# A change to a kernel

A Trainium2 kernel in raw Bass. Each change is traced through the code before it is run; then its result is given, and at the end why.

## The inputs

From the reference program:

~~~python
kernel_name = 'mk_gnn_preln_d2_gnn_r64_388e84'
~~~

The reference program's inputs, by name, type and shape:

~~~text
x: float32 [50000, 256]
src: int32 [12500]
dst: int32 [12500]
edge_attr_64: float32 [12500, 64]
edge_weight: float32 [12500]
L0_gnn_ln_g: float32 [256]
L0_gnn_ln_b: float32 [256]
L0_gnn_Wq: float32 [256, 256]
L0_gnn_bq: float32 [256]
L0_gnn_Wk: float32 [256, 256]
L0_gnn_bk: float32 [256]
L0_gnn_Wv: float32 [256, 256]
L0_gnn_bv: float32 [256]
L0_gnn_Wo: float32 [256, 256]
L0_gnn_bo: float32 [256]
L0_gnn_Wdk: float32 [256, 64]
L0_gnn_bdk: float32 [256]
L0_gnn_Wdv: float32 [256, 64]
L0_gnn_bdv: float32 [256]
L1_gnn_W: float32 [256, 256]
L1_gnn_b: float32 [256]
L1_gnn_W1: float32 [256, 256]
L1_gnn_b1: float32 [256]
L1_gnn_W2: float32 [256, 256]
L1_gnn_b2: float32 [256]
~~~

## The kernel

This version passes the check below. Parts that the changes do not touch are left out, as marked.

~~~python
from contextlib import ExitStack
import concourse.bass as bass
from concourse import mybir
P = 128
D = 256
R = 64
N = 50000
E = 12500
KC = D // P
EC = -(-E // P)
ET = E - (EC - 1) * P
G = 4
GN = G * P
NG = -(-N // GN)
GT = (N - (NG - 1) * GN) // G
COLS = NG * G
ROWS = NG * GN
assert ROWS - N >= P
MESSAGE_STEPS = 11
PAIR_STEPS = 5
NODE_STEPS = 9
EP = EC // 2
FILLS_FIRST = 60
FILLS_STEP = 5
CUTOFF = 5.0
EPS = 1e-5
PI = 3.14159265358979
F32 = mybir.dt.float32
BF16 = mybir.dt.bfloat16
F16 = mybir.dt.float16
I32 = mybir.dt.int32
ALU = mybir.AluOpType
ACT = mybir.ActivationFunctionType
class Step:
    def __init__(self, off, reg=None, unroll=1):
        self.off, self.reg, self.unroll = off, reg, unroll
    def back(self, n):
        return Step(self.off - n, self.reg, self.unroll)
    def within(self, count):
        return self.reg is not None or 0 <= self.off < count
    def past(self, n):
        return self.reg is not None or self.off >= n
    def value(self, add=0, times=1):
        if self.reg is None:
            return (self.off + add) * times
        return self.reg * (self.unroll * times) + (self.off + add) * times
    def slot(self, ring):
        return self.off % ring
    def pair(self):
        return self.off // 2 % 2
    def turns(self, ring, times=16, add=1):
        if self.reg is None:
            return times * (self.off // ring + add)
        return self.reg * (times * (self.unroll // ring)) + times * (self.off // ring + add)
def run_steps(eng, count, depth, unroll, warm, body):
    first = -(-(depth + warm) // unroll)
    last = (count - 1) // unroll
    for s in range(first * unroll):
        body(Step(s))
    with eng.Fori(first, last) as reg:
        for u in range(unroll):
            body(Step(u, reg, unroll))
    for s in range(last * unroll, count + depth):
        body(Step(s))
def build(nc, x, src, dst, edge_attr, edge_weight, ln_g, ln_b, Wq, bq, Wk, bk, Wv, bv, Wo, bo,
          Wdk, bdk, Wdv, bdv, W, b, W1, b1, W2, b2, out):
    ctx = ExitStack()
    with ctx:
        def sb(name, shape, dt=F32):
            return ctx.enter_context(nc.sbuf_tensor(name, shape, dt))
        def ring(name, n, shape, dt=F32):
            return [sb(f"{name}{i}", shape, dt) for i in range(n)]
        def sem(name):
            return ctx.enter_context(nc.semaphore(name))
        def sems(name, n):
            return [sem(f"{name}_{i}") for i in range(n)]
        sums0 = nc.dram_tensor("sums0_dram", (ROWS, D), F32).ap()
        sums1 = nc.dram_tensor("sums1_dram", (ROWS, D), F32).ap()
        table = nc.dram_tensor("table_dram", (P * COLS, 1), F32).ap()
        bank = ctx.enter_context(nc.psum_tensor("bank", [P, 8, 512], F32))
        identity = sb("identity", [P, P])
        before = sb("before", [P, 2 * P])
# ... lines 83 to 107 left out
        def temp(shape, dt=F32):
            return place(early, shape, dt)
# ... lines 110 to 164 left out
        s_fill, s_fill1, s_table = sem("s_fill"), sem("s_fill1"), sem("s_table")
        s_hot, s_hotw, s_hotmm, s_pass = sem("s_hot"), sem("s_hotw"), sem("s_hotmm"), sem("s_pass")
        s_fillrow, s_tab_sb, s_cos, s_zero = sem("s_fillrow"), sem("s_tab_sb"), sem("s_cos"), sem("s_zero")
        s_deg, s_rsq = sem("s_deg"), sem("s_rsq")
        s_endsf, s_turned, s_ready = sem("s_endsf"), sem("s_turned"), sem("s_ready")
        CG = ring("cg_", 3, [P, G, 2 * D])
        fill_b, fill_0 = CG[0][:, 0:2, :], CG[0][:, 2:4, :]
# ... lines 172 to 177 left out
        st = ring("st_", 2, [P, 4, 6])
        mv = ring("mv_", 2, [P, 4, 2])
        ve = ring("ve_", 2, [P, 4, 1])
        rs = ring("rs_", 2, [P, 4, 1])
        nb = ring("nb_", 2, [P, 4, 1])
        zT = ring("zT_", 2, [P, 2 * KC, P])
        aT = ring("aT_", 2, [R + 1, P])
        DS = ring("ds_", 2, [P, 2 * D])
        KD = ring("kd_", 2, [P, D])
# ... lines 187 to 191 left out
        EQ = ring("eq_", 2, [P, P])
        MSG = ring("msg_", 2, [P, D])
        ST = ring("stt_", 2, [P, KC, P])
        UB4 = sb("ub4", [P, 4, D])
        UB = [UB4[:, i, :] for i in range(4)]
# ... lines 197 to 207 left out
        def halved(t, i):
            return t[:, 2 * i:2 * i + 2, :].rearrange("p a d -> p (a d)").rearrange("p (a d) -> p a d", a=4)
# ... lines 210 to 213 left out
        EN = ring("en_", 2, [P, 2, 2 * P])
# ... lines 215 to 219 left out
        n_ic, n_row, n_c0, n_sc = sem("n_ic"), sems("n_row", 2), sems("n_c0", 2), sem("n_sc")
        (n_x1, n_st, n_mv, n_ve, n_rs, n_nb, n_h, n_eq, n_cnt, n_en, n_fst, n_idx, n_U, n_UB) = [
            sem("n_" + n) for n in "x1 st mv ve rs nb h eq cnt en fst idx U UB".split()]
        def part(width):
            return place(late, [P, width])
        X = [part(G * D) for _ in range(4)]
        X1 = [part(G * D) for _ in range(8)]
        H = [part(G * D) for _ in range(2)]
        H1 = [part(G * D) for _ in range(2)]
        AG = [part(G * D) for _ in range(2)]
        hT = [part(KC * GN) for _ in range(2)]
        rT = [part(KC * GN) for _ in range(2)]
        rooms = [t[:, 2 * i:2 * i + 2, :].rearrange("p a d -> p (a d)") for t in CG for i in range(2)]
        S0 = rooms[2:6]
        S1 = rooms[0:2] + [part(G * D) for _ in range(2)]
        b_st = ring("b_st_", 2, [P, 2 * G, 6])
        b_mv = ring("b_mv_", 2, [P, 2 * G, 2])
        b_ve, b_rs, b_nb = (ring(f"b_{n}_", 2, [P, 2 * G, 1]) for n in ("ve", "rs", "nb"))
        g_x, g_s0, g_s1, g_out = sems("g_x", 4), sems("g_s0", 4), sems("g_s1", 4), sems("g_out", 8)
        (g_st, g_mv, g_ve, g_rs, g_rsd, g_nb, g_h, g_xh, g_x1, g_h1, g_ag, g_T, g_hT, g_m1, g_rT, g_m2, g_fin) = [
            sem("g_" + n) for n in "st mv ve rs rsd nb h xh x1 h1 ag T hT m1 rT m2 fin".split()]
        s_end2 = sem("s_end2")
        def pass_on(eng, *waits):
            for s, v in waits:
                eng.wait_ge(s, v)
            if not all(isinstance(v, int) for _, v in waits):
                eng.sem_inc(s_pass)
        block = ctx.enter_context(nc.Block())
        @block.sync
        def _(sp):
            sp.wait_ge(s_zero, 1)
            full = (EC - 1) * P
            for i, t in enumerate((src, dst, edge_weight)):
                to = e_rows[:, i, :] if t.dtype == F32 else e_rows[:, i, :].bitcast(I32)
                sp.dma_start(to[0:EC - 1, :], t[0:full].rearrange("(c p) -> c p", p=P)).then_inc(s_rows, 16)
                sp.dma_start(to[EC - 1:EC, 0:ET], t[full:E].rearrange("(c p) -> c p", c=1)).then_inc(s_rows, 16)
            for i, w in enumerate((Wq, Wk, Wv, Wo, W)):
                sp.dma_start(w_raw[:, i, :, :], w.rearrange("(c p) k -> p c k", p=P)).then_inc(s_ldw, 16)
            for i, w in enumerate((Wdk, Wdv)):
                sp.dma_start(wd_raw[:, i, :, :], w.rearrange("(c p) k -> p c k", p=P)).then_inc(s_ldw, 16)
            sp.dma_start(w1_raw[:, :, :], W1.rearrange("(c p) k -> p c k", p=P)).then_inc(s_ldw, 16)
            sp.dma_start(w2_sb[:, :, :], W2.rearrange("(c p) k -> p c k", p=P)).then_inc(s_ldw, 16)
            with nc.allow_non_contiguous_dma(reason="256 numbers, one a partition"):
                for t, v in ((g_col, ln_g), (b_col, ln_b), (b0_col, b), (b1_col, b1)):
                    sp.dma_start(t[:, :], v.rearrange("(c p) -> p c", p=P)).then_inc(s_ldw, 16)
            for i, v in enumerate((bq, bk, bv, b2)):
                sp.dma_start(rows3[:, i * D:(i + 1) * D],
                             v.rearrange("(a d) -> a d", a=1).broadcast_to([3, D])).then_inc(s_ldw, 16)
            for i, v in enumerate((bdk, bdv)):
                sp.dma_start(wd_t[R:R + 1, i * D:(i + 1) * D], v.rearrange("(a d) -> a d", a=1)).then_inc(s_ldw, 16)
            sp.wait_ge(s_zero, 2)
            rows_b = fill_b.rearrange("p a d -> p (a d)")
            rows_0 = fill_0.rearrange("p a d -> p (a d)")
            for r in range(G):
                sp.dma_start(rows_b[:, r * D:(r + 1) * D],
                             bo.rearrange("(a d) -> a d", a=1).broadcast_to([P, D])).then_inc(s_fillrow, 16)
            def group(t, k, parts=P):
                return t[bass.ds(k.value(0, GN), parts * G), :].rearrange("(p j) d -> p (j d)", j=G)
            sp.wait_ge(s_fillrow, 16 * G)
            for i in range(FILLS_FIRST):
                sp.dma_start(group(sums0, Step(i)), rows_b).then_inc(s_fill, 16)
            sp.wait_ge(s_tab_sb, 1)
            sp.dma_start(table.rearrange("(p c) k -> p (c k)", p=P), dinv[:, :]).then_inc(s_table, 16)
            def load_edges(s):
                k = s
                if k.within(EC):
                    n = k.off if k.reg is None else None
                    rows = ET if n == EC - 1 else P
                    if k.past(4):
                        pass_on(sp, (m_T, k.value(-3)))
                    sp.dma_start(attr[k.slot(4)][0:rows, :],
                                 edge_attr[bass.ds(k.value(0, P), rows), :]).then_inc(m_attr[k.slot(4)], 16)
                    if k.past(4):
                        pass_on(sp, (m_eq, k.value(-3)))
                    sp.dma_start(row_d[k.slot(4)][:, 0:rows],
                                 dst[bass.ds(k.value(0, P), rows)].rearrange("(a e) -> a e", a=1)
                                 .broadcast_to([P, rows])).then_inc(m_row[k.slot(4)], 16)
                    sp.dma_start(group(sums1, k), rows_0).then_inc(s_fill1, 16)
                    if k.reg is None:
                        at0 = FILLS_FIRST + FILLS_STEP * k.off
                        for i in range(at0, min(at0 + FILLS_STEP, NG)):
                            sp.dma_start(group(sums0, Step(i)), rows_b).then_inc(s_fill, 16)
            assert NG == EC and NG - FILLS_FIRST <= 8 * FILLS_STEP
            run_steps(sp, EC, 0, 4, 8, load_edges)
            def load_src(s):
                k = s
                if k.within(EP):
                    rows = E - (EP - 1) * 2 * P if k.reg is None and k.off == EP - 1 else 2 * P
                    if k.past(2):
                        pass_on(sp, (n_eq, k.value(-1)))
                    sp.dma_start(row_s[k.slot(2)][:, 0:rows],
                                 src[bass.ds(k.value(0, 2 * P), rows)].rearrange("(a e) -> a e", a=1)
                                 .broadcast_to([P, rows])).then_inc(n_row[k.slot(2)], 16)
            run_steps(sp, EP, 0, 4, 4, load_src)
            sp.wait_ge(s_end2, 1)
            STORE = NODE_STEPS + 1
            def nodes(s):
                k = s
                if k.within(NG):
                    parts = GT if k.reg is None and k.off == NG - 1 else P
                    if k.past(4):
                        pass_on(sp, (g_xh, k.value(-3)))
                    sp.dma_start(X[k.slot(4)][0:parts, :],
                                 group(x, k, parts)).then_inc(g_x[k.slot(4)], 16)
                    if not k.past(1):
                        sp.wait_ge(n_idx, EP)
                        sp.wait_ge(n_U, EP)
                    if k.past(4):
                        pass_on(sp, (g_x1, k.value(-3)))
                    sp.dma_start(S0[k.slot(4)][0:parts, :], group(sums0, k, parts)).then_inc(g_s0[k.slot(4)], 16)
                k = s.back(2)
                if k.within(NG):
                    parts = GT if k.reg is None and k.off == NG - 1 else P
                    if not k.past(1):
                        sp.wait_ge(n_sc, 32 * EP)
                    if k.past(4):
                        pass_on(sp, (g_ag, k.value(-3)))
                    sp.dma_start(S1[k.slot(4)][0:parts, :], group(sums1, k, parts)).then_inc(g_s1[k.slot(4)], 16)
                k = s.back(STORE)
                if k.within(NG):
                    parts = GT if k.reg is None and k.off == NG - 1 else P
                    pass_on(sp, (g_fin, k.value(1)))
                    sp.dma_start(group(out, k, parts), X1[k.slot(8)][0:parts, :]).then_inc(g_out[k.slot(8)], 16)
            run_steps(sp, NG, STORE + 1, 8, 4, nodes)
            for q in range(8):
                sp.wait_ge(g_out[q], 16 * ((NG - q + 7) // 8))
        @block.gpsimd
        def _(pool):
            c = [0]
            def link(ins):
                c[0] += 1
                ins.then_inc(s_const, 1)
                pool.wait_ge(s_const, c[0])
            link(pool.memset(ones[:, :], 1.0))
            link(pool.memset(before[:, 0:P], 1.0))
            link(pool.affine_select(out=identity[:, :], in_=ones[:, :], compare_op=ALU.is_equal, fill=0.0,
                                    base=0, pattern=[[-1, P]], channel_multiplier=1))
# ... lines 357 to 364 left out
            last_entry = pool.to_reg(P * COLS - 1)
            def inv_sqrt(var, to, ready, done, k):
                width = var.shape[1]
                pool.wait_ge(ready, k.value(1))
                pool.tensor_tensor(to, var, minus_half[:, 0:width].rearrange("p (a b) -> p a b", b=1),
                                   ALU.pow).then_inc(done, 1)
            def scatter_add(sums, idx, rows, done):
                pool.indirect_dma_start(sums, bass.IndirectOffsetOnAxis(idx, 0), rows, None,
                                        bounds_check=last_row, compute_op=ALU.add).then_inc(done, 16)
            def gather(to, table, idx, bound, done):
                pool.indirect_dma_start(to, None, table, bass.IndirectOffsetOnAxis(idx, 0), bounds_check=bound,
                                        oob_is_err=True).then_inc(done, 16)
            def messages(s):
# ... lines 378 to 393 left out
                if k.within(EC):
                    if not k.past(1):
                        pool.wait_ge(s_table, 16)
                    gather(tab_d[pair][:, half, :], table, ib[pair][:, half, 2:3], last_entry, m_tab[pair])
                k = s.back(11)
# ... lines 399 to 406 left out
            run_steps(pool, EC, MESSAGE_STEPS, 4, 4, messages)
            pool.wait_ge(m_sc, 16 * EC)
            def messages2(s):
                k = s
# ... lines 411 to 421 left out
                k = s.back(5)
                if k.within(EP):
                    w = [(n_UB, k.value(1)), (n_idx, k.value(1))]
                    if k.past(1):
                        w.append((n_sc, k.value(0, 32)))
                    else:
                        w.append((s_fill1, 16 * NG))
                    pass_on(pool, *w)
                    for i in range(2):
                        scatter_add(sums1, sidx2[k.slot(4)][:, i:i + 1], UB[2 * k.slot(2) + i], n_sc)
            run_steps(pool, EP, PAIR_STEPS, 4, 4, messages2)
            def nodes(s):
                k = s
                if k.within(NG + 2):
                    inv_sqrt(b_ve[k.slot(2)][:, :, :], b_rs[k.slot(2)][:, :, :], g_ve, g_rs, k)
            run_steps(pool, NG, NODE_STEPS, 8, 4, nodes)
        @block.vector
        def _(dve):
            c = [0]
            def link(ins):
                c[0] += 1
                ins.then_inc(s_dve, 1)
                dve.wait_ge(s_dve, c[0])
            dve.memset(e_rows[:, :, :], 0.0).then_inc(s_zero, 1)
            dve.memset(fill_0, 0.0).then_inc(s_zero, 1)
            link(dve.memset(half_pi[:, :], PI / 2))
            link(dve.memset(ones3[:, :], 1.0))
# ... lines 449 to 490 left out
            link(dve.tensor_scalar(cut[:, :], away[:, :], PI / CUTOFF, None, ALU.mult))
            dve.tensor_scalar(cut[:, :], cut[:, :], PI, None, ALU.min).then_inc(s_cos, 1)
            dve.wait_ge(s_cos, 2)
            link(dve.tensor_scalar(cut[:, :], cut[:, :], 0.5, 0.5, ALU.mult, ALU.add))
# ... lines 495 to 497 left out
            def col(t, k, i=None):
                if i is not None:
                    return t[:, bass.ds(k.value(0), 1), i]
                at0 = t[:, bass.ds(k.value(0), 1)]
                return at0 if len(t.shape) == 2 else at0.rearrange("p a b -> p (a b)")
            def hot(s):
                k = s
                q = k.slot(4)
                if k.past(4):
                    dve.wait_ge(s_hotmm, k.value(-3))
                dve.tensor_scalar(hot_p[q][:, 0, :], iota_p[:, :], col(pkey, k, 1), None, ALU.is_equal)
                dve.tensor_copy(ew_now[q][:, :], ew_part[:, bass.ds(k.value(0), 1), :]
                                .rearrange("p a b -> p (a b)")).then_inc(s_hot, 1)
                dve.tensor_scalar(hot_c[q][:, :], iota_c[:, :], col(ckey, k, 1), None, ALU.is_equal)
                dve.tensor_scalar(hot_p[q][:, 1, :], iota_p[:, :], col(pkey, k, 1), col(ew_part, k, 0),
                                  ALU.is_equal, ALU.mult).then_inc(s_hot, 1)
# ... lines 514 to 541 left out
            def pair_of(t, k, *i):
                return t[(slice(None), bass.ds(k.value(0), 2), *i)]
            def indices(k):
                dve.tensor_copy(ib[k.pair()][:, :, :], pair_of(look, k, slice(None))).then_inc(m_ib, 1)
            def messages(s):
                a, h, t, m, f = s.back(1), s.back(3), s.back(5), s.back(7), s.back(9)
                u, q, v = s.back(1), m.slot(2), s.back(2)
                if v.within(EC + 2):
                    dve.wait_ge(m_rs, v.value(1))
                    dve.scalar_tensor_tensor(nb[v.slot(2)][:, :, :], mv[v.slot(2)][:, :, 0:1], -1.0,
                                             rs[v.slot(2)][:, :, :], ALU.mult, ALU.mult).then_inc(m_nb, 1)
                if m.within(EC):
                    dve.wait_ge(m_qkv, m.value(1))
                    dve.wait_ge(m_ds, m.value(1))
                    dve.tensor_tensor(KD[q][:, :], bank[:, 2 + q, 0:D], DS[q][:, 0:D], ALU.mult).then_inc(m_kd, 1)
                if a.within(EC):
                    dve.wait_ge(m_x[a.slot(4)], a.turns(4, 32))
                    for i in range(2):
                        ins = dve.bn_stats(st[u.slot(2)][:, i, :], X2[a.slot(4)][:, i, :])
# ... lines 561 to 570 left out
                if m.within(EC):
                    dve.wait_ge(m_row[m.slot(4)], m.turns(4))
                    if m.past(2):
                        dve.wait_ge(m_S, m.value(-1))
                    dve.tensor_scalar(EQ[q][:, :], row_d[m.slot(4)][:, :], col(dst_f, m), None,
                                      ALU.is_equal).then_inc(m_eq, 1)
                if u.within(EC + 2):
                    pass_on(dve, (m_st, u.value(1)))
                    for i in [0, 1] * a.within(EC) + [2, 3] * h.within(EC):
                        ins = dve.bn_aggr(mv[u.slot(2)][:, i, :], st[u.slot(2)][:, i, :])
                    ins.then_inc(m_mv, 1)
                if f.within(EC):
                    dve.wait_ge(m_S, f.value(1))
                    dve.tensor_copy(ST[f.slot(2)][:, :, :].rearrange("p k e -> p (k e)"),
                                    bank[:, 5, 0:KC * P]).then_inc(m_ST, 1)
                if u.within(EC + 2):
                    dve.wait_ge(m_mv, u.value(1))
                    dve.tensor_scalar(ve[u.slot(2)][:, :, :], mv[u.slot(2)][:, :, 1:2], EPS, None,
                                      ALU.add).then_inc(m_ve, 1)
# ... lines 590 to 609 left out
                if last:
                    dve.wait_ge(m_fst, f.turns(2, 1))
                    if f.past(4):
                        dve.wait_ge(m_sc, f.value(-3, 16))
                    dve.tensor_scalar(sidx[z][:, :], fst[z][:, :], dump_f[:, 0:1], None, ALU.add).then_inc(m_idx, 1)
                if a.within(EC) and a.slot(2) == 1:
                    dve.wait_ge(m_tab[a.pair()], a.turns(4, 32))
                    dve.tensor_tensor(pair_of(norm, a.back(1)), tab_d[a.pair()][:, :, 0],
                                      pair_of(ew_f, a.back(1)), ALU.mult).then_inc(m_keep, 1)
# ... lines 619 to 623 left out
            def cols(t, k, *i):
                return t[(slice(None), bass.ds(k.value(0, 2), 2), *i)]
            def ends(k):
                dve.tensor_copy(ic[k.slot(2)][:, :], cols(look, k, 0)).then_inc(n_ic, 1)
            ends(Step(0))
            def messages2(s):
                v = s.back(2)
                z = v.slot(2)
                if v.within(EP):
                    dve.wait_ge(n_rs, v.value(1))
                    dve.scalar_tensor_tensor(nb[z][:, 0:2, :], mv[z][:, 0:2, 0:1], -1.0,
                                             rs[z][:, 0:2, :], ALU.mult, ALU.mult).then_inc(n_nb, 1)
                a = s.back(1)
                q = a.slot(2)
                if a.within(EP):
                    dve.wait_ge(n_c0[q], a.turns(2, 32))
                    if a.past(2):
                        dve.wait_ge(n_h, a.value(-1))
                    dve.tensor_tensor(X1e[q], cols(kept, a, slice(None)), C0[q], ALU.add).then_inc(n_x1, 1)
                    dve.wait_ge(n_row[q], a.turns(2))
                    for i in range(2):
                        ins = dve.tensor_scalar(EQ2[q][:, i, :], row_s[q][:, :],
# ... lines 646 to 660 left out
                    dve.wait_ge(n_mv, a.value(1))
                    dve.tensor_scalar(ve[q][:, 0:2, :], mv[q][:, 0:2, 1:2], EPS, None, ALU.add).then_inc(n_ve, 1)
                    if a.past(2):
                        dve.wait_ge(n_U, a.value(-1))
                    for i in range(2):
                        ins = dve.tensor_scalar(EN[q][:, i, :], EQ2[q][:, i, :],
# ... lines 667 to 672 left out
                if k.within(EP):
# ... lines 674 to 676 left out
                    dve.tensor_scalar(sidx2[k.slot(4)][:, :], fst2[k.slot(4)][:, :], dump_f[:, 0:1], None,
                                      ALU.add).then_inc(n_idx, 1)
                k = s.back(-1)
                if k.within(EP):
                    if k.past(2):
                        pass_on(dve, (n_c0[k.slot(2)], k.back(2).turns(2, 32)))
                    ends(k)
            run_steps(dve, EP, PAIR_STEPS, 4, 4, messages2)
            dve.wait_ge(n_x1, EP)
            dve.sem_inc(s_end2)
            for i in range(2):
                link(dve.memset(b_mv[i][:, :, :], 0.0))
            def nodes(s):
                a, v, h = s, s.back(1), s.back(2)
                z = v.slot(2)
                if v.within(NG + 2):
                    r = s.back(3)
                    dve.wait_ge(g_rs, v.value(1))
                    if r.within(NG):
                        dve.tensor_tensor(b_rs[z][:, G:2 * G, 0], b_rs[z][:, G:2 * G, 0],
                                          dinv2[:, bass.ds(r.value(0, G), G)], ALU.mult).then_inc(g_rsd, 1)
                        dve.wait_ge(g_rsd, r.value(1))
                    dve.scalar_tensor_tensor(b_nb[z][:, :, :], b_mv[z][:, :, 0:1], -1.0, b_rs[z][:, :, :],
                                             ALU.mult, ALU.mult).then_inc(g_nb, 1)
                if h.within(NG):
                    dve.wait_ge(g_h, h.value(1))
                    if h.past(8):
                        dve.wait_ge(g_out[h.slot(8)], h.back(8).turns(8))
                    dve.tensor_tensor(X1[h.slot(8)], X[h.slot(4)], H[h.slot(2)], ALU.add).then_inc(g_xh, 1)
                if a.within(NG):
                    dve.wait_ge(g_x[a.slot(4)], a.turns(4))
                    for j in range(G):
                        ins = dve.bn_stats(b_st[a.slot(2)][:, j, :], X[a.slot(4)][:, j * D:(j + 1) * D])
                if h.within(NG):
                    dve.wait_ge(g_xh, h.value(1))
                    dve.wait_ge(g_s0[h.slot(4)], h.turns(4))
                    dve.tensor_tensor(X1[h.slot(8)], X1[h.slot(8)], S0[h.slot(4)], ALU.add).then_inc(g_x1, 1)
                    dve.wait_ge(g_x1, h.value(1))
                    for j in range(G):
                        ins = dve.bn_stats(b_st[a.slot(2)][:, G + j, :], X1[h.slot(8)][:, j * D:(j + 1) * D])
                if a.within(NG + 2):
                    ins.then_inc(g_st, 1)
                    pass_on(dve, (g_st, a.value(1)))
                    for j in list(range(G)) * a.within(NG) + list(range(G, 2 * G)) * h.within(NG):
                        ins = dve.bn_aggr(b_mv[a.slot(2)][:, j, :], b_st[a.slot(2)][:, j, :])
                    ins.then_inc(g_mv, 1)
                    dve.wait_ge(g_mv, a.value(1))
                    dve.tensor_scalar(b_ve[a.slot(2)][:, :, :], b_mv[a.slot(2)][:, :, 1:2], EPS, None,
                                      ALU.add).then_inc(g_ve, 1)
                k = s.back(4)
                if k.within(NG):
                    dve.wait_ge(g_h1, k.value(1))
                    if k.past(2):
                        dve.wait_ge(g_T, k.value(-1))
                    dve.wait_ge(g_s1[k.slot(4)], k.turns(4))
                    for j in range(G):
                        at0 = slice(j * D, (j + 1) * D)
                        ins = dve.scalar_tensor_tensor(AG[k.slot(2)][:, at0], S1[k.slot(4)][:, at0],
                                                       dinv[:, bass.ds(k.value(0, G) + j, 1)],
                                                       H1[k.slot(2)][:, at0], ALU.mult, ALU.add)
                    ins.then_inc(g_ag, 1)
                k = s.back(8)
                if k.within(NG):
                    dve.wait_ge(g_m2, k.value(1))
                    to = 4 + 2 * k.slot(2)
                    dve.tensor_tensor(X1[k.slot(8)], X1[k.slot(8)],
                                      bank[:, to:to + 2, :].rearrange("p a b -> p (a b)"), ALU.add).then_inc(g_fin, 1)
            run_steps(dve, NG, NODE_STEPS, 8, 4, nodes)
        @block.scalar
        def _(act):
            act.wait_ge(s_cos, 1)
            act.wait_ge(s_dve, 1)
            act.activation(cut[:, :], cut[:, :], ACT.Sin, bias=half_pi[:, 0:1], scale=-1.0).then_inc(s_cos, 1)
            for i in range(3):
                act.wait_ge(s_pre_pe, 2 + i)
# ... lines 752 to 761 left out
            def hot(s):
                q = s.slot(4)
                act.wait_ge(s_hot, s.value(0, 2) + 1)
                if s.past(4):
                    act.wait_ge(s_hotmm, s.value(-3))
                for i in (1, 2):
                    ins = act.activation(hot_p[q][:, 1 + i, :], hot_p[q][:, 0, :], ACT.Copy,
                                         scale=ew_now[q][:, i:i + 1])
                ins.then_inc(s_hotw, 1)
# ... lines 771 to 818 left out
            def messages2(s):
                k = s.back(4)
                q = k.slot(2)
                if k.within(EP):
                    act.wait_ge(n_U, k.value(1))
                    if k.past(2):
                        act.wait_ge(n_sc, k.value(-1, 32))
# ... lines 826 to 828 left out
                q = k.slot(2)
                if k.within(EP):
                    act.wait_ge(n_nb, k.value(1))
                    if k.past(2):
                        act.wait_ge(n_U, k.value(-1))
                    for i in range(2):
                        ins = act.activation(H1e[q][:, i, :], X1e[q][:, i, :], ACT.Relu, bias=nb[q][:, i, :],
                                             scale=rs[q][:, i, :])
                    ins.then_inc(n_h, 1)
            run_steps(act, EP, PAIR_STEPS, 4, 4, messages2)
            def nodes(s):
                k = s.back(5)
                if k.within(NG):
                    act.wait_ge(g_T, k.value(1))
                    if k.past(2):
                        act.wait_ge(g_m1, k.value(-1))
                    for c in range(KC):
                        ins = act.activation(hT[k.slot(2)][:, c * GN:(c + 1) * GN], bank[:, c, :], ACT.Copy)
                    ins.then_inc(g_hT, 1)
                k = s.back(3)
                if k.within(NG):
                    act.wait_ge(g_nb, k.value(3))
                    if k.past(2):
                        act.wait_ge(g_ag, k.value(-1))
                    for j in range(G):
                        ins = act.activation(H1[k.slot(2)][:, j * D:(j + 1) * D], X1[k.slot(8)][:, j * D:(j + 1) * D],
                                             ACT.Relu, bias=b_nb[k.slot(2)][:, G + j, :],
                                             scale=b_rs[k.slot(2)][:, G + j, :])
                    ins.then_inc(g_h1, 1)
                k = s.back(1)
                if k.within(NG):
                    act.wait_ge(g_nb, k.value(1))
                    if k.past(2):
                        act.wait_ge(g_xh, k.value(-1))
                    for j in range(G):
                        ins = act.activation(H[k.slot(2)][:, j * D:(j + 1) * D], X[k.slot(4)][:, j * D:(j + 1) * D],
                                             ACT.Relu, bias=b_nb[k.slot(2)][:, j, :], scale=b_rs[k.slot(2)][:, j, :])
                    ins.then_inc(g_h, 1)
                k = s.back(6)
                if k.within(NG):
                    act.wait_ge(g_m1, k.value(1))
                    if k.past(2):
                        act.wait_ge(g_m2, k.value(-1))
                    for c in range(KC):
                        ins = act.activation(rT[k.slot(2)][:, c * GN:(c + 1) * GN], bank[:, 2 + c, :], ACT.Relu,
                                             bias=b01_col[:, c:c + 1])
                    ins.then_inc(g_rT, 1)
            run_steps(act, NG, NODE_STEPS, 8, 4, nodes)
        @block.tensor
        def _(pe):
# ... lines 879 to 885 left out
            pe.wait_ge(s_ldw, 16 * 19)
            def turned(to, w):
                for k in range(KC):
                    for o in range(KC):
                        ins = pe.transpose(bank[:, to, k * D + o * P:k * D + (o + 1) * P],
                                           w[:, o, k * P:(k + 1) * P], identity[:, :])
                ins.then_inc(s_pre_pe, 1)
# ... lines 893 to 901 left out
            def hot(s):
                k = s
                q = k.slot(4)
                first, last = k.reg is None and k.off == 0, k.reg is None and k.off == EC - 1
                for i in range(3):
                    pe.wait_ge(*((s_hot, k.value(1, 2)) if i == 0 else (s_hotw, k.value(1))))
                    ins = pe.matmul(bank[:, 2, 0:COLS], hot_p[q][:, 1 + i, :], hot_c[q][:, :],
                                    start=first and i == 0, stop=last and i == 2)
                ins.then_inc(s_hotmm, 1)
# ... lines 911 to 928 left out
            def messages(s):
                k = s.back(5)
                if k.within(EC):
                    pe.wait_ge(m_z, k.value(1))
                    pe.wait_ge(m_attr[k.slot(4)], k.turns(4))
                    if k.past(1):
                        pe.wait_ge(m_zT, k.value(0))
# ... lines 936 to 982 left out
            def messages2(s):
                k = s.back(3)
                q = k.slot(2)
                if k.within(EP):
                    pe.wait_ge(n_en, k.value(1))
                    pe.wait_ge(n_h, k.value(1))
                    if k.past(2):
                        pe.wait_ge(n_UB, k.value(-1))
                    for to in range(2):
                        for i in range(2):
                            ins = pe.matmul(bank[:, q, to * D:(to + 1) * D], EN[q][:, i, to * P:(to + 1) * P],
                                            H1e[q][:, i, :], start=(i == 0), stop=(i == 1))
                    ins.then_inc(n_U, 1)
            run_steps(pe, EP, PAIR_STEPS, 4, 4, messages2)
            def nodes(s):
                k = s.back(5)
                if k.within(NG):
                    pe.wait_ge(g_ag, k.value(1))
                    if k.past(1):
                        pe.wait_ge(g_hT, k.value(0))
                    for c in range(KC):
                        for j in range(G):
                            ins = pe.transpose(bank[:, c, j * P:(j + 1) * P],
                                               AG[k.slot(2)][:, j * D + c * P:j * D + (c + 1) * P], identity[:, :])
                    ins.then_inc(g_T, 1)
                k = s.back(6)
                if k.within(NG):
                    pe.wait_ge(g_hT, k.value(1))
                    if k.past(1):
                        pe.wait_ge(g_rT, k.value(0))
                    for m in range(KC):
                        for c in range(KC):
                            ins = pe.matmul(bank[:, 2 + m, :], w01[:, c, m * P:(m + 1) * P],
                                            hT[k.slot(2)][:, c * GN:(c + 1) * GN], start=(c == 0),
                                            stop=(c == KC - 1))
                    ins.then_inc(g_m1, 1)
                k = s.back(7)
                if k.within(NG):
                    pe.wait_ge(g_rT, k.value(1))
                    if k.past(2):
                        pe.wait_ge(g_fin, k.value(-1))
                    for j in range(G):
                        to = bank[:, 4 + 2 * k.slot(2) + j // 2, (j % 2) * D:(j % 2 + 1) * D]
                        pe.matmul(to, ones3[:, :], bias3[:, 3 * D:], start=True, stop=False)
                        for c in range(KC):
                            ins = pe.matmul(to, rT[k.slot(2)][:, c * GN + j * P:c * GN + (j + 1) * P], w2_sb[:, c, :],
                                            start=False, stop=(c == KC - 1))
                    ins.then_inc(g_m2, 1)
            run_steps(pe, NG, NODE_STEPS, 8, 4, nodes)
_INS = ['x', 'src', 'dst', 'edge_attr_64', 'edge_weight', 'L0_gnn_ln_g', 'L0_gnn_ln_b', 'L0_gnn_Wq', 'L0_gnn_bq',
        'L0_gnn_Wk', 'L0_gnn_bk', 'L0_gnn_Wv', 'L0_gnn_bv', 'L0_gnn_Wo', 'L0_gnn_bo', 'L0_gnn_Wdk', 'L0_gnn_bdk',
        'L0_gnn_Wdv', 'L0_gnn_bdv', 'L1_gnn_W', 'L1_gnn_b', 'L1_gnn_W1', 'L1_gnn_b1', 'L1_gnn_W2', 'L1_gnn_b2']
def kernel(**inputs):
# ... lines 1036 to 1040 left out
    for name in _INS:
        a = np.ascontiguousarray(inputs[name])
        arrays[f"in_{name}_dram"] = a
        args.append(nc.dram_tensor(f"in_{name}_dram", a.shape, mybir.dt.from_np(a.dtype), kind="ExternalInput").ap())
    args.append(nc.dram_tensor("out_0_dram", (N, D), F32, kind="ExternalOutput").ap())
# ... lines 1046 to 1049 left out
~~~

## The check

Each version is built for the chip and then run in the instruction-level simulator with its race detector on. The run must end, and the outputs must be finite and agree with the reference within bounds. A version can fail by a data race, a semaphore race, a deadlock, NaN or inf, wrong values, a read of memory that it has not written, or a refusal by the build. The simulator fills memory that was never written with NaN and refuses most reads of bytes that still belong to an earlier tile. The race detector takes semaphore waits and drains, with what follows from them, as order. Queue order serves between TensorE's matmuls and transposes, except in the row-tile case below; on another engine it does not order a compute instruction's write after an earlier compute instruction's read, whatever the distance. It also counts as data races, when nothing orders them, two engines on one PSUM bank and 32-partition quadrant, reads included; two matmuls from different row tiles of one tiling mode into one bank and quadrant; and two Pool instructions in which different Q7 cores both read or both write the same 16 partitions, the cores being counted from each operand's start partition. A wait on an engine's compute instruction covers its earlier compute instructions. Most reads of SBUF or PSUM bytes last written under another tensor's name are refused, padding included.

## Change 1, to the kernel above

~~~diff
--- before.py
+++ after.py
@@ -18,9 +18,9 @@
 assert ROWS - N >= P
 MESSAGE_STEPS = 11
 PAIR_STEPS = 5
-NODE_STEPS = 9
+NODE_STEPS = 10
 EP = EC // 2
-FILLS_FIRST = 60
+FILLS_FIRST = 64
 FILLS_STEP = 5
 CUTOFF = 5.0
 EPS = 1e-5
@@ -230,20 +230,23 @@
         hT = [part(KC * GN) for _ in range(2)]
         rT = [part(KC * GN) for _ in range(2)]
         rooms = [t[:, 2 * i:2 * i + 2, :].rearrange("p a d -> p (a d)") for t in CG for i in range(2)]
-        S0 = rooms[2:6]
-        S1 = rooms[0:2] + [part(G * D) for _ in range(2)]
+        S1 = rooms[2:6]
         b_st = ring("b_st_", 2, [P, 2 * G, 6])
         b_mv = ring("b_mv_", 2, [P, 2 * G, 2])
         b_ve, b_rs, b_nb = (ring(f"b_{n}_", 2, [P, 2 * G, 1]) for n in ("ve", "rs", "nb"))
         g_x, g_s0, g_s1, g_out = sems("g_x", 4), sems("g_s0", 4), sems("g_s1", 4), sems("g_out", 8)
-        (g_st, g_mv, g_ve, g_rs, g_rsd, g_nb, g_h, g_xh, g_x1, g_h1, g_ag, g_T, g_hT, g_m1, g_rT, g_m2, g_fin) = [
-            sem("g_" + n) for n in "st mv ve rs rsd nb h xh x1 h1 ag T hT m1 rT m2 fin".split()]
+        (g_st, g_mv, g_ve, g_rs, g_rsd, g_nb, g_h, g_xh, g_h1, g_ag, g_T, g_hT, g_m1, g_rT, g_m2, g_fin) = [
+            sem("g_" + n) for n in "st mv ve rs rsd nb h xh h1 ag T hT m1 rT m2 fin".split()]
         s_end2 = sem("s_end2")
         def pass_on(eng, *waits):
             for s, v in waits:
                 eng.wait_ge(s, v)
             if not all(isinstance(v, int) for _, v in waits):
                 eng.sem_inc(s_pass)
+        def group(t, k, parts=P):
+            return t[bass.ds(k.value(0, GN), parts * G), :].rearrange("(p j) d -> p (j d)", j=G)
+        def parts_of(k):
+            return GT if k.reg is None and k.off == NG - 1 else P
         block = ctx.enter_context(nc.Block())
         @block.sync
         def _(sp):
@@ -253,6 +256,12 @@
                 to = e_rows[:, i, :] if t.dtype == F32 else e_rows[:, i, :].bitcast(I32)
                 sp.dma_start(to[0:EC - 1, :], t[0:full].rearrange("(c p) -> c p", p=P)).then_inc(s_rows, 16)
                 sp.dma_start(to[EC - 1:EC, 0:ET], t[full:E].rearrange("(c p) -> c p", c=1)).then_inc(s_rows, 16)
+            sp.wait_ge(s_zero, 2)
+            rows_b = fill_b.rearrange("p a d -> p (a d)")
+            rows_0 = fill_0.rearrange("p a d -> p (a d)")
+            for r in range(G):
+                sp.dma_start(rows_b[:, r * D:(r + 1) * D],
+                             bo.rearrange("(a d) -> a d", a=1).broadcast_to([P, D])).then_inc(s_fillrow, 16)
             for i, w in enumerate((Wq, Wk, Wv, Wo, W)):
                 sp.dma_start(w_raw[:, i, :, :], w.rearrange("(c p) k -> p c k", p=P)).then_inc(s_ldw, 16)
             for i, w in enumerate((Wdk, Wdv)):
@@ -267,14 +276,6 @@
                              v.rearrange("(a d) -> a d", a=1).broadcast_to([3, D])).then_inc(s_ldw, 16)
             for i, v in enumerate((bdk, bdv)):
                 sp.dma_start(wd_t[R:R + 1, i * D:(i + 1) * D], v.rearrange("(a d) -> a d", a=1)).then_inc(s_ldw, 16)
-            sp.wait_ge(s_zero, 2)
-            rows_b = fill_b.rearrange("p a d -> p (a d)")
-            rows_0 = fill_0.rearrange("p a d -> p (a d)")
-            for r in range(G):
-                sp.dma_start(rows_b[:, r * D:(r + 1) * D],
-                             bo.rearrange("(a d) -> a d", a=1).broadcast_to([P, D])).then_inc(s_fillrow, 16)
-            def group(t, k, parts=P):
-                return t[bass.ds(k.value(0, GN), parts * G), :].rearrange("(p j) d -> p (j d)", j=G)
             sp.wait_ge(s_fillrow, 16 * G)
             for i in range(FILLS_FIRST):
                 sp.dma_start(group(sums0, Step(i)), rows_b).then_inc(s_fill, 16)
@@ -282,6 +283,11 @@
             sp.dma_start(table.rearrange("(p c) k -> p (c k)", p=P), dinv[:, :]).then_inc(s_table, 16)
             def load_edges(s):
                 k = s
+                if k.reg is None and k.off == 4:
+                    for i in range(FILLS_FIRST, NG):
+                        if (i - FILLS_FIRST) % FILLS_STEP == 0:
+                            sp.wait_ge(m_mv, (i - FILLS_FIRST) // FILLS_STEP + 1)
+                        sp.dma_start(group(sums0, Step(i)), rows_b).then_inc(s_fill, 16)
                 if k.within(EC):
                     n = k.off if k.reg is None else None
                     rows = ET if n == EC - 1 else P
@@ -294,13 +300,12 @@
                     sp.dma_start(row_d[k.slot(4)][:, 0:rows],
                                  dst[bass.ds(k.value(0, P), rows)].rearrange("(a e) -> a e", a=1)
                                  .broadcast_to([P, rows])).then_inc(m_row[k.slot(4)], 16)
+                k = s.back(LATER)
+                if k.within(EC):
                     sp.dma_start(group(sums1, k), rows_0).then_inc(s_fill1, 16)
-                    if k.reg is None:
-                        at0 = FILLS_FIRST + FILLS_STEP * k.off
-                        for i in range(at0, min(at0 + FILLS_STEP, NG)):
-                            sp.dma_start(group(sums0, Step(i)), rows_b).then_inc(s_fill, 16)
-            assert NG == EC and NG - FILLS_FIRST <= 8 * FILLS_STEP
-            run_steps(sp, EC, 0, 4, 8, load_edges)
+            LATER = 8
+            assert NG == EC
+            run_steps(sp, EC, LATER, 4, 4, load_edges)
             def load_src(s):
                 k = s
                 if k.within(EP):
@@ -316,30 +321,23 @@
             def nodes(s):
                 k = s
                 if k.within(NG):
-                    parts = GT if k.reg is None and k.off == NG - 1 else P
                     if k.past(4):
                         pass_on(sp, (g_xh, k.value(-3)))
-                    sp.dma_start(X[k.slot(4)][0:parts, :],
-                                 group(x, k, parts)).then_inc(g_x[k.slot(4)], 16)
-                    if not k.past(1):
-                        sp.wait_ge(n_idx, EP)
-                        sp.wait_ge(n_U, EP)
-                    if k.past(4):
-                        pass_on(sp, (g_x1, k.value(-3)))
-                    sp.dma_start(S0[k.slot(4)][0:parts, :], group(sums0, k, parts)).then_inc(g_s0[k.slot(4)], 16)
-                k = s.back(2)
-                if k.within(NG):
-                    parts = GT if k.reg is None and k.off == NG - 1 else P
+                    sp.dma_start(X[k.slot(4)][0:parts_of(k), :], group(x, k, parts_of(k))
+                                 ).then_inc(g_x[k.slot(4)], 16)
+                k = s.back(4)
+                if k.within(NG):
                     if not k.past(1):
                         sp.wait_ge(n_sc, 32 * EP)
                     if k.past(4):
                         pass_on(sp, (g_ag, k.value(-3)))
-                    sp.dma_start(S1[k.slot(4)][0:parts, :], group(sums1, k, parts)).then_inc(g_s1[k.slot(4)], 16)
+                    sp.dma_start(S1[k.slot(4)][0:parts_of(k), :], group(sums1, k, parts_of(k))
+                                 ).then_inc(g_s1[k.slot(4)], 16)
                 k = s.back(STORE)
                 if k.within(NG):
-                    parts = GT if k.reg is None and k.off == NG - 1 else P
                     pass_on(sp, (g_fin, k.value(1)))
-                    sp.dma_start(group(out, k, parts), X1[k.slot(8)][0:parts, :]).then_inc(g_out[k.slot(8)], 16)
+                    sp.dma_start(group(out, k, parts_of(k)), X1[k.slot(8)][0:parts_of(k), :]
+                                 ).then_inc(g_out[k.slot(8)], 16)
             run_steps(sp, NG, STORE + 1, 8, 4, nodes)
             for q in range(8):
                 sp.wait_ge(g_out[q], 16 * ((NG - q + 7) // 8))
@@ -431,8 +429,13 @@
                         scatter_add(sums1, sidx2[k.slot(4)][:, i:i + 1], UB[2 * k.slot(2) + i], n_sc)
             run_steps(pool, EP, PAIR_STEPS, 4, 4, messages2)
             def nodes(s):
+                k = s.back(2)
+                if k.within(NG):
+                    pass_on(pool, (g_xh, k.value(1)))
+                    pool.dma_start(X1[k.slot(8)][0:parts_of(k), :], group(sums0, k, parts_of(k)),
+                                   accum_op=ALU.add).then_inc(g_s0[k.slot(4)], 16)
                 k = s
-                if k.within(NG + 2):
+                if k.within(NG + 3):
                     inv_sqrt(b_ve[k.slot(2)][:, :, :], b_rs[k.slot(2)][:, :, :], g_ve, g_rs, k)
             run_steps(pool, NG, NODE_STEPS, 8, 4, nodes)
         @block.vector
@@ -687,10 +690,9 @@
             for i in range(2):
                 link(dve.memset(b_mv[i][:, :, :], 0.0))
             def nodes(s):
-                a, v, h = s, s.back(1), s.back(2)
+                a, v, h, r, t = s, s.back(1), s.back(2), s.back(4), s.back(3)
                 z = v.slot(2)
-                if v.within(NG + 2):
-                    r = s.back(3)
+                if v.within(NG + 3):
                     dve.wait_ge(g_rs, v.value(1))
                     if r.within(NG):
                         dve.tensor_tensor(b_rs[z][:, G:2 * G, 0], b_rs[z][:, G:2 * G, 0],
@@ -707,23 +709,26 @@
                     dve.wait_ge(g_x[a.slot(4)], a.turns(4))
                     for j in range(G):
                         ins = dve.bn_stats(b_st[a.slot(2)][:, j, :], X[a.slot(4)][:, j * D:(j + 1) * D])
-                if h.within(NG):
-                    dve.wait_ge(g_xh, h.value(1))
-                    dve.wait_ge(g_s0[h.slot(4)], h.turns(4))
-                    dve.tensor_tensor(X1[h.slot(8)], X1[h.slot(8)], S0[h.slot(4)], ALU.add).then_inc(g_x1, 1)
-                    dve.wait_ge(g_x1, h.value(1))
+                k = s.back(9)
+                if k.within(NG):
+                    dve.wait_ge(g_m2, k.value(1))
+                    to = 4 + 2 * k.slot(2)
+                    dve.tensor_tensor(X1[k.slot(8)], X1[k.slot(8)],
+                                      bank[:, to:to + 2, :].rearrange("p a b -> p (a b)"), ALU.add).then_inc(g_fin, 1)
+                if t.within(NG):
+                    dve.wait_ge(g_s0[t.slot(4)], t.turns(4))
                     for j in range(G):
-                        ins = dve.bn_stats(b_st[a.slot(2)][:, G + j, :], X1[h.slot(8)][:, j * D:(j + 1) * D])
-                if a.within(NG + 2):
+                        ins = dve.bn_stats(b_st[a.slot(2)][:, G + j, :], X1[t.slot(8)][:, j * D:(j + 1) * D])
+                if a.within(NG + 3):
                     ins.then_inc(g_st, 1)
                     pass_on(dve, (g_st, a.value(1)))
-                    for j in list(range(G)) * a.within(NG) + list(range(G, 2 * G)) * h.within(NG):
+                    for j in list(range(G)) * a.within(NG) + list(range(G, 2 * G)) * t.within(NG):
                         ins = dve.bn_aggr(b_mv[a.slot(2)][:, j, :], b_st[a.slot(2)][:, j, :])
                     ins.then_inc(g_mv, 1)
                     dve.wait_ge(g_mv, a.value(1))
                     dve.tensor_scalar(b_ve[a.slot(2)][:, :, :], b_mv[a.slot(2)][:, :, 1:2], EPS, None,
                                       ALU.add).then_inc(g_ve, 1)
-                k = s.back(4)
+                k = s.back(5)
                 if k.within(NG):
                     dve.wait_ge(g_h1, k.value(1))
                     if k.past(2):
@@ -735,12 +740,6 @@
                                                        dinv[:, bass.ds(k.value(0, G) + j, 1)],
                                                        H1[k.slot(2)][:, at0], ALU.mult, ALU.add)
                     ins.then_inc(g_ag, 1)
-                k = s.back(8)
-                if k.within(NG):
-                    dve.wait_ge(g_m2, k.value(1))
-                    to = 4 + 2 * k.slot(2)
-                    dve.tensor_tensor(X1[k.slot(8)], X1[k.slot(8)],
-                                      bank[:, to:to + 2, :].rearrange("p a b -> p (a b)"), ALU.add).then_inc(g_fin, 1)
             run_steps(dve, NG, NODE_STEPS, 8, 4, nodes)
         @block.scalar
         def _(act):
@@ -837,7 +836,7 @@
                     ins.then_inc(n_h, 1)
             run_steps(act, EP, PAIR_STEPS, 4, 4, messages2)
             def nodes(s):
-                k = s.back(5)
+                k = s.back(6)
                 if k.within(NG):
                     act.wait_ge(g_T, k.value(1))
                     if k.past(2):
@@ -845,15 +844,15 @@
                     for c in range(KC):
                         ins = act.activation(hT[k.slot(2)][:, c * GN:(c + 1) * GN], bank[:, c, :], ACT.Copy)
                     ins.then_inc(g_hT, 1)
-                k = s.back(3)
-                if k.within(NG):
-                    act.wait_ge(g_nb, k.value(3))
+                k = s.back(4)
+                if k.within(NG):
+                    act.wait_ge(g_nb, k.value(4))
                     if k.past(2):
                         act.wait_ge(g_ag, k.value(-1))
                     for j in range(G):
                         ins = act.activation(H1[k.slot(2)][:, j * D:(j + 1) * D], X1[k.slot(8)][:, j * D:(j + 1) * D],
-                                             ACT.Relu, bias=b_nb[k.slot(2)][:, G + j, :],
-                                             scale=b_rs[k.slot(2)][:, G + j, :])
+                                             ACT.Relu, bias=b_nb[k.back(-3).slot(2)][:, G + j, :],
+                                             scale=b_rs[k.back(-3).slot(2)][:, G + j, :])
                     ins.then_inc(g_h1, 1)
                 k = s.back(1)
                 if k.within(NG):
@@ -864,7 +863,7 @@
                         ins = act.activation(H[k.slot(2)][:, j * D:(j + 1) * D], X[k.slot(4)][:, j * D:(j + 1) * D],
                                              ACT.Relu, bias=b_nb[k.slot(2)][:, j, :], scale=b_rs[k.slot(2)][:, j, :])
                     ins.then_inc(g_h, 1)
-                k = s.back(6)
+                k = s.back(7)
                 if k.within(NG):
                     act.wait_ge(g_m1, k.value(1))
                     if k.past(2):
@@ -995,7 +994,7 @@
                     ins.then_inc(n_U, 1)
             run_steps(pe, EP, PAIR_STEPS, 4, 4, messages2)
             def nodes(s):
-                k = s.back(5)
+                k = s.back(6)
                 if k.within(NG):
                     pe.wait_ge(g_ag, k.value(1))
                     if k.past(1):
@@ -1005,7 +1004,7 @@
                             ins = pe.transpose(bank[:, c, j * P:(j + 1) * P],
                                                AG[k.slot(2)][:, j * D + c * P:j * D + (c + 1) * P], identity[:, :])
                     ins.then_inc(g_T, 1)
-                k = s.back(6)
+                k = s.back(7)
                 if k.within(NG):
                     pe.wait_ge(g_hT, k.value(1))
                     if k.past(1):
@@ -1016,7 +1015,7 @@
                                             hT[k.slot(2)][:, c * GN:(c + 1) * GN], start=(c == 0),
                                             stop=(c == KC - 1))
                     ins.then_inc(g_m1, 1)
-                k = s.back(7)
+                k = s.back(8)
                 if k.within(NG):
                     pe.wait_ge(g_rT, k.value(1))
                     if k.past(2):
~~~

### Trace

1. The diff, in order.
- `NODE_STEPS` 9 to 10, so `STORE` is 11. `FILLS_FIRST` 60 to 64.
- `S0` and semaphore `g_x1` go; `S1 = rooms[2:6]`, the halves of CG[1] and CG[2]. `group` moves outward, and `parts_of` replaces the inline `parts`.
- SP: the `rows_b` loads go ahead of the weights. The sums0 fills 64..97 are issued at step 4 behind `m_mv`. The sums1 fills come `LATER` = 8 steps on.
- SP nodes: the S0 load and its waits on `n_idx`, `n_U` go; the S1 load is at back(4).
- Pool nodes: an accumulating DMA from sums0 into X1 (`g_s0`) at back(2); `inv_sqrt` runs for `NG + 3` indices.
- DVE nodes: second statistics at back(3), dinv2 scaling at back(4), AG at back(5), final add at back(9) and earlier in the body.
- ACT: hT back(6), H1 back(4) with `g_nb` of k+4 and slots of `k.back(-3)`, rT back(7). PE: back(6), (7), (8).

2. Sizes: NG = ceil(50000/512) = 98, EC = 98, EP = 49. GT = (50000 - 49664)/4 = 84. Node loops have depth 10, unroll 8, warm 4: static steps 0..15, loop 16..95, static 96..107. SP with depth 12 runs 0..109, and its last store is at 97+11 = 108.

3. Can the new `m_mv` waits at SP step 4 hang? Fills 64, 69, ..., 94 wait for 1..7. `m_mv` = 7 comes from DVE step 7 (u = 6), where m = 0 needs `m_row[0]` and PE at back(5) needs attr 2. SP has issued edges 0..3 by then, and the table before the loop. On the printed lines this closes. Left-out lines in messages cannot be judged.

4. Are all sums1 rows filled? `load_edges` has depth 8, so its static head is 0..11, its loop 12..95 and its tail 96..105. back(8) reaches 97 at step 105, which gives 98 fills, and `16 * NG` is met before the first scatter into sums1.

5. Is S1 in CG[1], CG[2] free at its first load? SP waits `n_sc, 32 * EP`. Each scatter followed pool's `n_UB` and `n_idx` waits, and `n_UB` follows ACT's `n_U` wait. The removed waits are implied by this one. S1 reuse waits on `g_ag` of k-3, which closes it.

6. Is the accumulating DMA legal and ordered? It is issued from GpSimd, and the Trainium skill, "DMA: Bandwidth & Descriptors", ties accumulate during DMA to SWDGE. Pool waits `g_xh` of k+1 after DVE's X1 write, and sums0's scatters were closed by `pool.wait_ge(m_sc, 16 * EC)`. DVE waits on `g_s0` at step k+3 before its reads. DMA k+4 waits on `g_xh` of k+5, made at DVE step k+6, so two increments of one `g_s0` slot do not mix. The last transfer covers 84 partitions; the others hold X+H data already.

7. Does the pipeline hang? In DVE step s, `g_xh` for node s-2 precedes `g_ve` of s+1, while pool step s wants `g_xh` s-1 and then `g_ve` s+1. DVE's `g_s0` wait for s-3 is served at pool step s-1. The final add for s-9 needs PE step s-1, which needs ACT step s-2 and AG of DVE step s-2. X1 reuse at DVE step s needs the store of s-10 at SP step s+1, whose `g_fin` came at DVE step s-1. No cycle.

8. Are the statistics indices right? Node k's second half is made at a = k+3, scaled with r = v-3 = k, and read at slot (k+3)%2 after `g_nb` k+4. For k = 97 that is index 100, within `NG + 3`. Values agree.

9. Is `b_rs` safe against reuse? Pool's index v+2 overwrites all of `b_rs[v % 2]`. Its readers on ACT are H(v) and H1(v-3), both in ACT step v+1, H1 first. DVE step v+2 waits `g_h` of v+1 in the h branch, before its `g_ve` increment v+3, which pool awaits. For a middle value v = 50: ACT step 51 does H1(47), then H(50); DVE step 52 waits `g_h` 51, then increments `g_ve` to 53. The wait on H covers H1, so the steady state closes.

10. Does that hold in the tail? Take v = 98. Slot 0 is read by H1(95) at ACT step 99; there is no H(98), since `k.within(NG)` fails. Pool index 100, which `NG + 3` adds, writes `b_rs[0]` after `g_ve` reaches 101, incremented in DVE step 100. There h = 98, so no `g_h` wait is made. The wait on `g_h1` 96, which would cover H1(95), stands in the AG branch (k = 95) of step 100, after the `g_ve` increment.

11. Does another path order it? Before its `g_ve` increment, DVE step 100 waits:
- `g_rs` 100: pool's own index 99, from `g_ve` 100.
- `g_m2` 92: PE index 91 at PE step 99, needing `g_rT` 92, which is ACT step 98; the PE work ahead of it needs `g_hT` 93, also ACT step 98.
- `g_s0` for t = 97: pool after `g_xh` 98, from `g_h` 98, ACT step 98.
- Step 99's AG branch waited `g_h1` 95, which is H1(94).
- `g_T` 93 there is PE step 98, earlier still.

None reaches H1(95) in ACT step 99. The first later ACT event, `g_rT` 93, reaches DVE only through `g_m2` 93 in step 101. In pool step 100 the accumulate branch has k = 98 and is skipped.

12. Was this hole there before? Formerly H1(k) used index k+2 and indices ended at 99. Index 99 overwrote slot 1 of index 97, read by H1(95) and H(97); DVE step 99 waited `g_h` 98. Index 98's slot was never rewritten. The third extra index creates the overwrite.

13. Is `b_nb` hit too? DVE writes index 100 at step 101, after the `g_h1` 96 wait in step 100. That closes; only `b_rs` is open.

14. Other rings: PSUM banks 4..7 are guarded by `g_fin` k-1, AG by `g_T`, H1 by `g_ag`, X by `g_xh`. The moved final add at step s touches node s-9, whose X1 slot differs from those of s-2 and s-3.

15. Weighing: the one fault found is ACT's read of `b_rs[0][:, G+j, :]` as scale for H1(95) against pool's `inv_sqrt` write of index 100. No semaphore orders them, whatever the timing. The race detector takes only waits and drains, with what follows from them, as order between engines, so a data race is the forecast, late in the node phase.

Verdict before the run: it fails with a data race (chance of passing: 8 in 100).

### Result

The version failed with a data race.

~~~text
RaceCondition: Single-core race (core 0)
WRITE(b_rs_0) without proper synchronization with prior op READ(b_rs_0) which is Activation instruction #2286, but this WRITE is only synchronized with Activation instructions through #2283.
Prior Instruction I-5854 : ACT Activation wait:S[g_ag]>=94 out=[dt.float32@kept_set+15360:[[25088, 128], [1, 256]]] in=[dt.float32@kept_set+11264:[[25088, 128], [1, 256]], dt.float32@b_nb_0_set+4:[[8, 128], [1, 1]], dt.float32@b_rs_0_set+4:[[8, 128], [1, 1]], 0] func=ActivationFunctionType.Relu 
Current Instruction I-1485 :  PL TensorTensor wait:S[g_ve]>=101 out=[dt.float32@b_rs_0_set:[[8, 128], [1, 8]]] in=[dt.float32@b_ve_0_set:[[8, 128], [1, 8]], dt.float32@minus_half_set:[[8, 128], [1, 8]]] op=AluOpType.pow  update:S[g_rs]++1
~~~

## Trying a fix

Steps 10 and 11 found it. Instruction #2286 is the first activation of H1(95), hence `S[g_ag]>=94`; pool's `S[g_ve]>=101` write of `b_rs_0` is index 100. #2283 ends rT(92). DVE must wait for `g_h1` 96 before `g_ve` reaches 101.

~~~diff
--- before.py
+++ after.py
@@ -721,4 +721,6 @@
                         ins = dve.bn_stats(b_st[a.slot(2)][:, G + j, :], X1[t.slot(8)][:, j * D:(j + 1) * D])
                 if a.within(NG + 3):
+                    if not h.within(NG):
+                        dve.wait_ge(g_h1, a.value(-4))
                     ins.then_inc(g_st, 1)
                     pass_on(dve, (g_st, a.value(1)))
~~~

The wait occurs only at a = 100, for `g_h1` 96, so the `g_ve` increment that pool awaits follows all four reads of H1(95). No cycle arises: ACT step 99 needs `g_nb` 99 and `g_ag` 94, both from earlier DVE steps, and PE step 99 needs `g_ag` 94 too. Index 99 is still covered by `g_h` 98. A fault in left-out lines or in the final steps remains possible, but this race sat almost at the end. Chance of passing: 88 in 100.

The patched version was refused by the build.

~~~text
ValueError: I-3434: sem-ge-imm wait on semaphore #214 (g_h1) compares with -4, which the hardware reads as unsigned 4294967292. A wait value must be between 0 and 2147483647.
  line 1048, in kernel: r = run_bass_kernel_spmd(nc, [arrays], core_ids=[0])
~~~

### A second try, on top of the first

The first cause is neither confirmed nor refuted, since the build refused the program before any simulation; the patch fell short in its guard. The message names a wait on `g_h1` that compares with -4. `within` is false on both sides of the range: at static step 0, h has offset -2, so `not h.within(NG)` holds and `a.value(-4)` gives -4. Step 1 would give -3 in the same way. The patch meant only the tail, where h is 98 and a is 100. A repair has to shut out the head and keep the wait for 96. `h.past(NG)` is false at offsets -2 and -1 and true at 98. It is also true for every loop step, so `not h.within(NG)` must stay beside it, being false there. The race on `b_rs_0` found in steps 10 and 11 still needs this wait.

~~~diff
--- before.py
+++ after.py
@@ -721,5 +721,5 @@
                         ins = dve.bn_stats(b_st[a.slot(2)][:, G + j, :], X1[t.slot(8)][:, j * D:(j + 1) * D])
                 if a.within(NG + 3):
-                    if not h.within(NG):
+                    if h.past(NG) and not h.within(NG):
                         dve.wait_ge(g_h1, a.value(-4))
                     ins.then_inc(g_st, 1)
~~~

Steps 0 and 1 and the loop now emit no such wait; step 100 emits one, for 96. DVE then increments `g_ve` to 101 only after H1(95), so pool's write of index 100 follows the reads. The awaited ACT step 99 depends on DVE steps up to 99 alone, hence no deadlock. What remains is a fault hidden behind the race in the last steps, where the printed `b_nb`, `b_mv` and X1 orders appear closed. Chance of passing: 91 in 100.

The patched version passed the check.

The run confirms that the wait for 96 closes the race without deadlock; the patched version was not run on a chip. It cures the fault and gives up the overlap of H1(95) with the `bn_aggr` and EPS instructions of DVE step 100; the `bn_stats` instructions of that step are issued before the wait. "#2283 ends rT(92)" in the first try is wrong: it ends rT(91), at ACT step 98, which brings `g_rT` to 92; rT(92) follows in step 99.

## Why change 1 failed

The deciding rule, stated by the check, is that only waits and drains, with what follows from them, order one engine against another. The Trainium skill's overview likewise says that engines synchronize only through semaphores.

Before the change the indices ended at 99, so index 98's slot was not rewritten and `g_h` 98 covered the last overwrite.

A chip can be harmed: an early write gives node 95 the inverse square root made for node 97, before its `dinv2` factor; not run.

The trace in hindsight. The forecast was right, and for the real cause. Steps 10 and 11 decided it.

Step 11's last ACT event, `g_rT` 93, is the first awaited one later than H1(95) on the path through PE. H1(95)'s own increment, `g_h1` 96, is the one step 10 treats.

Step 3 and step 5 rested partly on left-out lines of the message loops. The patched version keeps those parts, and its run reports nothing against them.

To carry over. When a software pipeline gains a stage and an extra drain index, recheck each ring slot rewritten in the tail: a reader protected only through another branch's wait loses its cover once that branch's `within` test fails.
